# A change to a kernel

A Trainium2 kernel in raw Bass. Each change is traced through the code before it is run; then its result is given, and at the end why.

## The inputs

From the reference program:

~~~python
kernel_name = 'mk_conv_preact_d2_conv_nchw512_r2_0f2770'
~~~

The reference program's inputs, by name, type and shape:

~~~text
x: float32 [2, 256, 32, 32]
L0_conv_norm_w: float32 [256]
L0_conv_norm_b: float32 [256]
L0_conv_in_proj_w: float32 [1024, 256]
L0_conv_conv_w: float32 [512, 1, 4]
L0_conv_conv_b: float32 [512]
L0_conv_x_proj_w: float32 [48, 512]
L0_conv_dt_proj_w: float32 [512, 16]
L0_conv_dt_proj_b: float32 [512]
L0_conv_A_log: float32 [512, 16]
L0_conv_D: float32 [512]
L0_conv_out_proj_w: float32 [256, 512]
L1_conv_qkv_w: float32 [768, 256]
L1_conv_dw_w: float32 [768, 1, 5, 5]
L1_conv_pw_w: float32 [96, 8, 8]
L1_conv_proj_w: float32 [256, 512]
L1_conv_bn_gamma: float32 [256]
L1_conv_bn_beta: float32 [256]
L1_conv_bn_mean: float32 [256]
L1_conv_bn_var: float32 [256]
~~~

## The kernel

This version passes the check below. Parts that the changes do not touch are left out, as marked.

~~~python
import itertools
from contextlib import ExitStack
import concourse.bass as bass
from concourse import mybir
ALU = mybir.AluOpType
ACT = mybir.ActivationFunctionType
F32 = mybir.dt.float32
BF16 = mybir.dt.bfloat16
P = 128
B = 2
C = 256
CT = C // P
HW = 32
L = HW * HW
HALF = 512
DI = 512
# ... lines 17 to 20 left out
KC = 4
# ... lines 22 to 24 left out
QN = 4
# ... lines 26 to 29 left out
HD = 8
PATCH_W = 4
EDGE = 2
AROWS = HW // 2 + EDGE
ACOLS = HW // PATCH_W + 1
# ... lines 35 to 42 left out
PADW = HW + 4
# ... lines 44 to 51 left out
def mamba_attention_kernel(nc, a, out):
    with ExitStack() as ctx:
# ... lines 54 to 57 left out
        X = sb("X", [P, B, CT, L])[:, :, :, :]
        arena = sb("arena", [P, 20480])
        mid = sb("mid", [P, 20608])
        def view(t, at, *shape):
# ... lines 62 to 66 left out
            return t[:, at:at + n].rearrange(pat, **dict(zip(names, shape)))
        XG = X
        SQ = view(arena, 0, B, CT, L)
        RS = view(arena, 8192, B, L)
        XDB = view(arena, 16384, B, HALF)
# ... lines 72 to 74 left out
        XC = view(mid, 0, NG, L)
# ... lines 76 to 87 left out
        PATCH = tuple(view(arena, 8 * AREA * s, 2, PATCH_W, AROWS, ACOLS) for s in range(2))
# ... lines 89 to 91 left out
        TAPW = view(arena, 18560, GROUPS, ROWBLOCKS, 2, PATCH_W)
# ... lines 93 to 101 left out
        QR = (view(mid, 4096, 4, L), view(mid, 16512, 4, L))
# ... lines 103 to 117 left out
        FOLDED = ((win_rest[:, 0:C], win_rest[:, C:]), (view(mid, 0, 4, C)[:, 0], view(mid, 0, 4, C)[:, 1]),
# ... lines 119 to 143 left out
        APROD = sb("APROD", [P, HW, HW])
        PS = ctx.enter_context(nc.psum_tensor("PS", [P, 8, HALF], F32))
        def pair(k):
            return PS[:, 2 * k:2 * k + 2, :].rearrange("p a b -> p (a b)")
        def bank(k, c):
            return PS[:, 2 * k + c, :]
# ... lines 150 to 166 left out
        def tapped(t, q):
            at = taps_at + HD * HD * t + q
            step = list(wpr_flat.ap[0])
            return bass.AP(wpr_flat.tensor, at, [step, [1, PATCH_W], [1, WINDOW]])
# ... lines 171 to 185 left out
        def project_bank(v):
            return bank(0, v % 2)
# ... lines 188 to 223 left out
        names = """ld_dwq pwq_rd tap_rd mx_ps mq_rd ld_x_b0 ld_x_b1 ld_cst ld_cols ld_win ld_xp ld_dtw ld_taps st_taps ld_mix ld_pw ld_tap ld_w1 ld_x1 ld_c0 ld_c1 ld_dt0 ld_dt1 ld_dt2 ld_dt3 ld_sel ld_wo ld_g0 ld_g1 ld_g2 ld_g3 st_d0 st_d1 st_d2 ld_q0 ld_q1 ld_q2 raw_rd inv_rd inv_ps wpr_rd c_st dt_st0 dt_st1 dt_st2 dt_st3 dt_st4 dt_st5 dt_st6 dt_st7 cleared
# ... lines 225 to 231 left out
            tap_mv wt_rd cv_ps cv_rd vk_ps ks_rd ksum_rd vkb_rd vkt_rd gw_ps gw_rd den_ps den_ln den_rd bc_ps o_rd pr_ps pr_rd st_out""".split()
        S = {n: sem(n) for n in names}
# ... lines 234 to 240 left out
        PAIR_USERS = ("z0 x6 V3 z1 xd1 z4 tr5 tr6 y0".split(),
# ... lines 242 to 244 left out
        LEFT_BY_HEAD = (("ln_lnv", 4), ("ln_lnv", 2), ("ld_cst", 16), ("ln_cent", 4))
        def pair_of(what, i):
            return next(k for k, users in enumerate(PAIR_USERS) if f"{what}{i}" in users)
        def freed(what, i):
            k = pair_of(what, i)
            at = PAIR_USERS[k].index(f"{what}{i}")
            if at == 0:
                name, value = LEFT_BY_HEAD[k]
                return S[name], value
            last = PAIR_USERS[k][at - 1]
# ... lines 255 to 269 left out
        def _(sp):
# ... lines 271 to 274 left out
            sp.wait_ge(S["cleared"], 3)
# ... lines 276 to 279 left out
            sp.wait_ge(S["cleared"], 4)
# ... lines 281 to 284 left out
            def spread_weights():
                sp.wait_ge(S["ld_taps"], 16 * QT)
                for t in range(QT):
                    for c in range(2):
                        for y in range(2):
                            sp.dma_start(tap_rows[c, t * P:(t + 1) * P, PATCH_W * y:PATCH_W * y + PATCH_W, :], tapped(t, HD * y + PATCH_W * c)).then_inc(S["st_taps"], 16)
# ... lines 291 to 294 left out
            def load_dt(k, g, n, two):
                b, h = divmod(k, 2)
                tiles = slice(2 * two, 2 * two + 2)
# ... lines 298 to 305 left out
            def store_c(b):
                sp.wait_ge(S["xd_rd"], 2 * b + 2)
                for c in range(2):
                    sp.dma_start(c_rows[b][:, c * HALF:(c + 1) * HALF], XDB[64 * c + R + NS:64 * c + XD, b, :]).then_inc(S["c_st"], 16)
# ... lines 310 to 344 left out
            for q in range(QN * STEPS):
                s, part = divmod(q, QN)
                k = s // DT_
                for half, g, n, two in spread.get(q, ()):
                    sp.wait_ge(S["da_rd"], q)
                    if half == 2 and g == 0:
                        sp.wait_ge(S["u_ps"], STEPS // 2)
                    if half == 3 and g == 1:
                        sp.wait_ge(S["u_ps"], STEPS)
                    if half == 3 and g >= 2:
                        sp.wait_ge(S["y_rd"], 2 * DT_)
                    load_dt(half, g, n, two)
                if part == 0 and s % DT_ == 2 and 0 < k < STEPS // DT_ - 1:
                    sp.wait_ge(S["g_rd"], DT_ * k)
                    load_c(k + 1)
                if q == QN * (STEPS * 3 // 4 + 2):
                    sp.wait_ge(S["da_rd"], QN * STEPS * 3 // 4)
                    sp.dma_start(WOUT[:, :, :], a["wout"].rearrange("(t p) n -> p t n", p=P)).then_inc(S["ld_wo"], 16)
            sp.wait_ge(S["u_ps"], 2 * STEPS)
            sp.dma_start(WPR, a["wpr"].rearrange("(t p) n -> p t n", p=P)).then_inc(S["ld_w1"], 16)
            sp.wait_ge(S["y_ps"], STEPS)
            sp.dma_start(WQ, a["wq"].rearrange("(t p) n -> p t n", p=P)).then_inc(S["ld_w1"], 16)
            for b in range(B):
                sp.dma_start(X[:, b], a["x"][b].rearrange("(t p) l -> p t l", p=P)).then_inc(S["ld_x1"], 16)
            sp.dma_start(DWQ, a["dw"][0:P]).then_inc(S["ld_dwq"], 16)
            sp.dma_start(PWQ, a["pw"][0:P]).then_inc(S["ld_dwq"], 16)
            def load_taps(n):
                t = ORDER[n]
                if n:
                    sp.wait_ge(S["tap_mv"], 2 * n)
                for c in range(2):
                    sp.dma_start(TAPR[64 * c:64 * c + 64], tap_rows[c, t * P:(t + 1) * P].rearrange("(g i) r m -> (i r) g m", i=HD)).then_inc(S["ld_tap"], 16)
            def take_patches(k, half):
                n, b = MADE[k]
                slot, use = slot_of(k)
                sp.wait_ge(st_patch[slot], 16 * use + 16)
                if n >= 2:
                    sp.wait_ge(S["cv_ps"], CHUNKS * (n - 2) + 2 * half + 2)
                for c in range(2):
                    rows = patch_rows[k, c:c + P * 8 * AREA].rearrange("(g r m) -> r g m", g=GROUPS, m=AREA)
                    sp.dma_start(TAKEN[n % 2][64 * c:64 * c + 64, 8 * half:8 * half + 8, b, :], rows[:, 8 * half:8 * half + 8, :]).then_inc(ld_taken[2 * (n % 2) + half], 16)
            def store_q(q):
                n, j = divmod(q, CHUNKS)
                sp.wait_ge(S["cv_rd"], q + 1)
                for pp in range(2):
                    rows = slice(GROUPS * (2 * j + pp), GROUPS * (2 * j + pp) + GROUPS)
                    for b in range(B):
                        at = (2 * pp + b) * P
                        sp.dma_start(QR[b][rows, 2 + ORDER[n], :], TMP[q % 3][:, at:at + P]).then_inc(ld_q[q % 3], 16)
            sp.wait_ge(S["st_taps"], 16 * QT * 4)
            load_taps(0)
            for k in (0, 1, 3):
                take_patches(k, 0)
                take_patches(k, 1)
            load_taps(1)
            take_patches(4, 0)
            take_patches(4, 1)
            for n in range(2, CONVS):
                one, two = MADE.index((n, 0)), MADE.index((n, 1))
                take_patches(one, 0)
                take_patches(two, 0)
                load_taps(n)
                take_patches(one, 1)
                take_patches(two, 1)
            for j in range(CHUNKS):
# ... lines 410 to 416 stand in the diff
        def _(pool):
            pool.memset(EPSC[:, :], EPS).then_inc(S["cleared"], 1)
            pool.memset(EPSA[:, :], EPS_ATT).then_inc(S["cleared"], 1)
            pool.memset(DTW[:, :], 0.0).then_inc(S["cleared"], 1)
            pool.memset(wpr_flat[:, 0:QT * HD * HD], 0.0).then_inc(S["cleared"], 1)
            pool.memset(XDB[:, :, :], 1.0).then_inc(S["cleared"], 1)
            pool.wait_ge(S["ld_cst"], 16)
            pool.wait_ge(S["ld_cols"], 16)
            pool.tensor_tensor(DIAGD, IDENT.unsqueeze(1).broadcast_to([P, DT_, P]),
                               DD.unsqueeze(2).broadcast_to([P, DT_, P]), ALU.mult).then_inc(S["diagd_rd"], 1)
            def times_x(e):
                pool.wait_ge(S["xc_rd"], e + 1)
                pool.wait_ge(S["dt_rd"], e + 1)
                if e >= 2:
                    pool.wait_ge(S["dxt_ps"], e - 1)
                pool.tensor_tensor(DXB[:, e % 2], dt(e), XC[:, e], ALU.mult).then_inc(S["dx_rd"], 1)
            for e in range(NG):
                times_x(e)
            pool.wait_ge(S["dxt_ps"], NG - 1)
            pool.memset(mid[:, 16384 + HALF:16384 + HALF + 1], 0.0).then_inc(S["zero_d"], 1)
            for s in range(STEPS):
                b, h, nq, g = step_of(s)
                k = s // DT_
                pool.wait_ge(S["scan_rd"], 2 * s + 2)
                if h == 0:
                    pool.tensor_copy(CARRY[:, DT_ * b + g, nq, :], HB[s % 4][:, :, HALF - 1]).then_inc(S["kept"], 1)
                    pool.wait_ge(S["kept"], NQ * DT_ * b + DT_ * nq + g + 1)
                pool.wait_ge(ld_crow[k % 2], 16 * QN * (k // 2 + 1))
                pool.tensor_tensor(HB[s % 4], HB[s % 4], CROW[:, k % 2:k % 2 + 1, :].broadcast_to([P, QN, HALF]), ALU.mult).then_inc(S["g_rd"], 1)
            pool.wait_ge(S["u_ps"], 2 * STEPS)
            pool.wait_ge(S["scan_rd"], 2 * STEPS)
            pool.wait_ge(S["y_ps"], STEPS)
            def place_taps(n):
                pool.wait_ge(S["ld_tap"], 32 * (n + 1))
                if n:
                    pool.wait_ge(S["wt_rd"], 2 * ROWBLOCKS * n)
                rows = TAPR[:, :, 0:2 * ROWBLOCKS * HD - PATCH_W].rearrange("p g (k x) -> p g k x", x=PATCH_W)[:, :, ::2, :]
                for y in range(2):
                    pool.tensor_copy(TAPW[:, :, :, 1 - y, ::-1], rows[:, :, y::2, :]).then_inc(S["tap_mv"], 1)
            def mix_taps(h):
                n, half = divmod(h, 2)
                t = ORDER[n]
                shape = [P, 8, HD, HD]
                pool.wait_ge(S["tap_mv"], 2 * n + 2)
                pool.wait_ge(S["ld_pw"], 32)
                if h >= 2:
                    pool.wait_ge(S["cv_ps"], 2 * (h - 1))
                for y in range(ROWBLOCKS):
                    pool.tensor_tensor(WCONV[h % 2][:, :, y], TAPW[:, 8 * half:8 * half + 8, y].rearrange("p g y x -> p g (y x)").unsqueeze(2).broadcast_to(shape),
                                       PWR[:, GROUPS * t + 8 * half:GROUPS * t + 8 * half + 8, :].unsqueeze(3).broadcast_to(shape), ALU.mult).then_inc(S["wt_rd"], 1)
            place_taps(0)
            mix_taps(0)
            mix_taps(1)
            pool.wait_ge(S["op_ps"], UNITS)
            edges = arena[:, 0:2 * 8 * AREA]
            by_pixel = edges.rearrange("p (k a b) -> p k a b", a=AROWS, b=ACOLS)
            for row in (0, AROWS - 1):
                pool.memset(by_pixel[:, :, row, :], 0.0).then_inc(S["pad_zero"], 1)
            by_row = edges.rearrange("p (k x a b) -> p k x a b", x=PATCH_W, a=AROWS, b=ACOLS)
            pool.memset(by_row[:, :, 0:2, 1:AROWS - 1, 0], 0.0).then_inc(S["pad_zero"], 1)
            pool.memset(by_row[:, :, 2:4, 1:AROWS - 1, ACOLS - 1], 0.0).then_inc(S["pad_zero"], 1)
            for part in (PADQ[:, 0:EDGE, :], PADQ[:, PADW - EDGE:, :], PADQ[:, EDGE:PADW - EDGE, 0:EDGE], PADQ[:, EDGE:PADW - EDGE, PADW - EDGE:]):
                pool.memset(part, 0.0).then_inc(S["pad_zero"], 1)
            pool.wait_ge(S["ld_dwq"], 32)
# ... lines 481 to 488 left out
        def _(act):
            act.dma_start(COLS[:, :], a["cols"]).then_inc(S["ld_cols"], 16)
            act.dma_start(cst[:, :, :], a["cst"]).then_inc(S["ld_cst"], 16)
# ... lines 492 to 494 left out
            act.wait_ge(S["cleared"], 2)
            def group_rstd(n):
                ph, b = divmod(n, B)
                cols = slice(CT * b, CT * b + CT)
# ... lines 499 to 502 left out
            def squares(b, c):
                part = slice(c * HALF, (c + 1) * HALF)
                for t in range(CT):
                    act.wait_ge(S["ln_cent"], 4 * b + 2 * c + t + 1)
                    act.activation(SQ[:, b, t, part], XG[:, b, t, part], ACT.Square).then_inc(S["ln_sq"], 1)
# ... lines 508 to 513 left out
            def pixel_affine(b, c):
                for t in range(CT):
                    part = XG[:, b, t, c * HALF:(c + 1) * HALF]
                    act.wait_ge(S["ln_mul"], 4 * b + 2 * c + t + 1)
                    act.activation(part, part, ACT.Identity, bias=NB[:, t:t + 1], scale=NW[:, t:t + 1]).then_inc(S["ln_aff"], 1)
            def out_rstd(u):
                part = slice(2 * u, 2 * u + 2)
                act.wait_ge(S["on_stat"], 2 * u + 2)
                act.activation(RSO[:, part], MVO[:, part, 1], ACT.Ln, bias=EPSC[:, :]).then_inc(S["on_lnv"], 1)
                act.wait_ge(S["on_lnv"], u + 1)
                act.activation(RSO[:, part], RSO[:, part], ACT.Exp, scale=-0.5).then_inc(S["on_rstd"], 1)
# ... lines 525 to 546 left out
            def take_xdbl(b):
                act.wait_ge(S["xd_ps"], b + 1)
                act.wait_ge(S["cleared"], 5)
                for c in range(2):
                    rows = slice(64 * c, 64 * c + XD)
                    act.activation(XDB[rows, b], bank(pair_of("xd", b), 0)[rows, :], ACT.Copy).then_inc(S["xd_rd"], 1)
# ... lines 553 to 636 left out
            def decay(q):
# ... lines 638 to 645 left out
                for i in (2 * p, 2 * p + 1):
                    at, first = (i - 2 * p) * HALF, 0 if h else i % 2
                    act.activation(DECAY[q % 3][:, at + first:at + HALF], DTR[2 * b + h][g][:, i, first:HALF], ACT.Exp,
# ... lines 649 to 678 left out
            def take_qkv(k):
                n, b = MADE[k]
                act.wait_ge(S["qkv_ps"], k + 1)
                src = pair(qkv_pair(k)).rearrange("p (a y b x) -> p y x a b", y=2, b=HW // PATCH_W, x=PATCH_W)
                if n == CONVS:
# ... lines 684 to 687 left out
                    for r in range(0, HW, HD):
                        act.activation(PADQ[:, EDGE + r:EDGE + r + HD, EDGE:EDGE + HW], pair(qkv_pair(k))[:, r * HW:(r + HD) * HW].rearrange("p (y x) -> p y x", x=HW), ACT.Copy).then_inc(S["pad_rd"], 1)
                    inner = PADQ[:, EDGE:EDGE + HW, EDGE:EDGE + HW].rearrange("p (a y) (b x) -> p y x a b", y=2, x=PATCH_W)
                    act.wait_ge(S["pad_rd"], 4 * k + 4)
                    q = QR[b][:, ORDER[n]].rearrange("p (y x a b) -> p y x a b", y=2, x=PATCH_W, b=HW // PATCH_W)
# ... lines 693 to 712 left out
                if is_q(n):
                    q = QR[b][:, ORDER[n]].rearrange("p (y x a b) -> p y x a b", y=2, x=PATCH_W, b=HW // PATCH_W)
# ... lines 715 to 729 left out
            def take_conv(q):
                n, j = divmod(q, CHUNKS)
                e = PIXEL_USES.index(q)
                act.wait_ge(S["tr_ps"], e + 1)
                if n >= 2:
                    act.wait_ge(S["vk_ps"], 4)
                src = bank(2, e % 2).rearrange("p (b c r) -> p b c r", b=B, r=HD)
                cols = slice(32 * j, 32 * j + 32)
                if ORDER[n] < 4:
                    act.activation(KT[:, :, 1, :, cols].rearrange("p b r c -> p b c r"), src, ACT.Relu).then_inc(S["kv_rd"], 1)
                else:
                    act.activation(VT[:, :, 1, :, j, 0:32].rearrange("p b r c -> p b c r"), src, ACT.Copy).then_inc(S["kv_rd"], 1)
            def take_mix(b):
                act.wait_ge(S["mx_ps"], b + 1)
                src = pair(0).rearrange("p (a y b x) -> p y x a b", y=2, b=HW // PATCH_W, x=PATCH_W)
                q = QR[b][:, 2 + ORDER[CONVS]].rearrange("p (y x a b) -> p y x a b", y=2, x=PATCH_W, b=HW // PATCH_W)
                for y in range(2):
                    act.activation(q[:, y], src[:, y], ACT.Relu).then_inc(S["mq_rd"], 1)
            def folded(s):
                b, w = group_of(s)
                act.wait_ge(S["gw_ps"], s + 1)
                if w % 2:
                    act.wait_ge(S["qkv_ps"], B * QT)
                act.activation(FOLDED[w][b], bank(3, s % 2)[:, 0:C], ACT.Copy).then_inc(S["gw_rd"], 1)
            def reciprocal(a):
                act.wait_ge(S["den_ps"], a + 1)
                if a:
                    act.wait_ge(S["bc_ps"], 2 * a)
                act.activation(DEN, den_bank(a), ACT.Ln, bias=EPSA[:, :]).then_inc(S["den_ln"], 1)
                act.wait_ge(S["den_ln"], a + 1)
                act.activation(DEN, DEN, ACT.Exp, scale=-1.0).then_inc(S["den_rd"], 1)
            def act_steps(steps):
                for what, i in steps:
                    if what == "qkv":
                        take_qkv(i)
                    elif what == "raw":
                        take_raw(*i)
                    elif what == "mix":
                        take_mix(i)
                    elif what == "fold":
                        folded(i)
                    elif what == "den":
                        reciprocal(i)
            take_qkv(0)
            take_qkv(1)
            group_rstd(3)
            take_raw(0, 0)
            take_raw(0, 1)
            take_raw(1, 0)
            take_raw(1, 1)
            take_qkv(2)
            take_qkv(3)
            take_raw(3, 0)
            take_raw(3, 1)
            take_qkv(4)
            act.preload_act_table_set(LN_EXP)
            take_raw(4, 0)
            take_raw(4, 1)
            take_qkv(5)
            folded(0)
            take_qkv(6)
            for n in range(CONVS):
                for j in range(CHUNKS):
                    q = CHUNKS * n + j
                    if q - 1 in PIXEL_USES:
                        take_conv(q - 1)
                    act_steps(after(n, j))
# ... lines 797 to 803 stand in the diff
                pe.matmul(bank(GN_PAIR[ph][b], 0)[:, 0:CT], GRP8, MV[:, CT * b:CT * b + CT, 0], start=True, stop=True).then_inc(S["gn_mu_ps"], 1)
            def group_var(n):
                ph, b = divmod(n, B)
                pe.wait_ge(S["gn_v"], n + 1)
                pe.matmul(bank(GN_PAIR[ph][b], 1)[:, 0:CT], GRP8, GV[:, CT * b:CT * b + CT], start=True, stop=True).then_inc(S["gn_var_ps"], 1)
            def pixel_mean(b, c):
                pe.wait_ge(S["in_out"], 6 if b else 2 * c + 2)
                for t in range(CT):
                    mm = pe.matmul(bank(MEAN_PAIR[b], c), ONES, XG[:, b, t, c * HALF:(c + 1) * HALF], start=(t == 0), stop=(t == CT - 1))
                mm.then_inc(S["ln_mu_ps"], 1)
            def pixel_var(b, c):
                pe.wait_ge(S["ln_sq"], 4 * b + 2 * c + 2)
# ... lines 816 to 823 stand in the diff
            group_var(1)
            pe.wait_ge(S["gn_rstd"], 1)
            pixel_var(0, 0)
            pixel_var(0, 1)
            pe.wait_ge(S["gn_rstd"], 2)
            pixel_mean(1, 0)
            pixel_mean(1, 1)
            def project_in(what, e):
                b, m = divmod(e, DT_)
                pe.wait_ge(*freed(what, e))
                at = m * P if what == "x" else DI + m * P
                for c in range(2):
                    pe.wait_ge(S["ln_out"], 4 * b + 2 * c + 2)
                    for t in range(CT):
                        mm = pe.matmul(bank(pair_of(what, e), c), WIN[:, t, at:at + P], XG[:, b, t, c * HALF:(c + 1) * HALF], start=(t == 0), stop=(t == CT - 1))
                mm.then_inc(S["xi_ps" if what == "x" else "zi_ps"], 1)
            def xdbl(b, t):
                if t == 0:
                    pe.wait_ge(*freed("xd", b))
                pe.wait_ge(S["xc_rd"], DT_ * b + t + 1)
                for c in range(2):
                    mm = pe.matmul(bank(pair_of("xd", b), 0)[64 * c:64 * c + XD, :], XPW[:, t, :], XC[:, DT_ * b + t, c * HALF:(c + 1) * HALF],
                                   start=(t == 0), stop=(t == DT_ - 1))
                if t == DT_ - 1:
                    mm.then_inc(S["xd_ps"], 1)
            def b_by_time(b):
                pe.wait_ge(S["xd_rd"], 2 * b + 2)
                for j in range(BLK):
                    c, at = j // 4 * 64, j % 4 * P
                    mm = pe.matmul(bank(pair_of("xd", b), j // 4)[:, j % 4 * NS:(j % 4 + 1) * NS], XDB[c:c + 64, b, at:at + P], IDENT[c:c + 64, c + R:c + R + NS], start=True, stop=True)
                mm.then_inc(S["bt_ps"], 1)
            def dt_preact(e):
                b, g = divmod(e, DT_)
                pe.wait_ge(S["xd_rd"], 2 * b + 2)
                pe.wait_ge(*freed("V", e))
                for c in range(2):
                    rows = slice(64 * c, 64 * c + 64)
                    mm = pe.matmul(bank(pair_of("V", e), c), DTW[rows, g * P:(g + 1) * P], XDB[rows, b, :], start=True, stop=True)
                mm.then_inc(S["v_ps"], 1)
            def dx_by_time(e):
                pe.wait_ge(S["dx_rd"], e + 1)
                pe.wait_ge(*freed("tr", e))
                for j in range(BLK):
                    mm = pe.transpose(bank(pair_of("tr", e), j // 4)[:, (j % 4) * P:(j % 4 + 1) * P], DXB[:, e % 2, j * P:(j + 1) * P], IDENT)
                mm.then_inc(S["dxt_ps"], 1)
            def rates_by_four():
                pe.wait_ge(*freed("rates", 0))
                pe.wait_ge(S["rate_rd"], 1)
                for i in range(QN):
                    for n in range(QN):
                        to = bank(pair_of("rates", 0), 0)[32 * n:32 * n + 32, NS * i:NS * i + NS].rearrange("p (g n) -> p g n", g=DT_)
                        mm = pe.matmul(to, IDENT[:, 32 * i:32 * i + 32], RATES.rearrange("p g (q n) -> p g n q", n=QN)[:, :, n, :], start=True, stop=True)
                mm.then_inc(S["quad_ps"], 1)
            def late_rates_by_four():
                pe.wait_ge(*freed("halves", 0))
                pe.wait_ge(S["rate_rd"], B)
                for i in range(QN):
                    for n in range(QN):
                        to = bank(pair_of("halves", 0), 0)[32 * n:32 * n + 32, NS * i:NS * i + NS].rearrange("p (g n) -> p g n", g=DT_)
                        mm = pe.matmul(to, IDENT[:, 32 * i:32 * i + 32], RATES1.rearrange("p g (q n) -> p g n q", n=QN)[:, :, n, :], start=True, stop=True)
                mm.then_inc(S["quad_ps"], 1)
            pe.wait_ge(S["ld_win"], 16)
            project_in("x", 0)
# ... lines 887 to 946 left out
            def state_sum(s, c):
                b, h, nq, g = step_of(s)
                at = c * HALF // 2
                part = slice(at, at + HALF // 2)
# ... lines 951 to 955 left out
                if nq == 1 + c:
                    for i in range(QN):
                        pe.matmul(PS[32 * i:32 * i + 32, g, part], DIAGD[:, g, 32 * i:32 * i + 32], XC[:, DT_ * b + g, h * HALF + at:h * HALF + at + HALF // 2],
                                  start=False, stop=False)
                for i in range(QN):
                    mm = pe.matmul(PS[32 * i:32 * i + 32, g, part], SUMQ[:, :], HB[s % 4][:, i, part], start=(nq == 0 and c == 0), stop=(nq == NQ - 1 and c == 1))
# ... lines 962 to 979 left out
            def out_proj(u):
                b, i = divmod(u, BLK // 2)
                pe.wait_ge(S["y_rd"], (BLOCKS if b else B) * DT_)
                for k in range(2):
                    at = (2 * i + k) * P
                    for t in range(DT_):
                        mm = pe.matmul(unit_bank(u)[:, k * C:k * C + C], XC[:, DT_ * b + t, at:at + P], WOUT[:, t, :], start=(t == 0), stop=(t == DT_ - 1))
                mm.then_inc(S["op_ps"], 1)
            def out_back(u):
# ... lines 989 to 997 left out
                for k in range(2):
                    for t in range(CT):
                        at = (2 * (i % 2) + k) * P
                        mm = pe.transpose(back_bank(c, t)[:, at:at + P], XOP[:, u, k, t * P:(t + 1) * P], IDENT)
# ... lines 1002 to 1027 left out
            def raw_by_pixel(k, half):
# ... lines 1029 to 1034 left out
                for j in range(4):
                    at = (4 * half + j) * P
                    mm = pe.transpose(bank(2, e % 2)[:, j * P:(j + 1) * P], RAW[i % 2][:, at:at + P], IDENT)
# ... lines 1038 to 1046 left out
            def conv(q):
# ... lines 1048 to 1057 left out
                for pp in range(2):
                    for y in range(ROWBLOCKS):
                        for g in range(2):
                            at = 4 * j + 2 * pp + g
                            rows = TAKEN[n % 2][:, at, :, :].rearrange("p b (a x) -> p b a x", x=ACOLS)[:, :, y:y + HW // 2, 0:HW // PATCH_W]
                            w = WCONV[half][:, at % 8, y].rearrange("p o r -> p (o r)")
                            mm = pe.matmul(bank(1, q % 2)[64 * g:64 * g + 64, 256 * pp:256 * pp + 256], w, rows, start=(y == 0), stop=(y == ROWBLOCKS - 1))
                mm.then_inc(S["cv_ps"], 1)
            def states(s):
                b, k = s % 2, s // 2 % 2
                n = s // 4 * 2 + 1
                if k == 0:
                    pe.wait_ge(S["kv_rd"], PIXEL_USES.index((MADE.index((n, b)), 1)) + 1)
                else:
                    pe.wait_ge(S["kv_rd"], PIXEL_USES.index(CHUNKS * n + CHUNKS - 1) + 1)
                if s == 0:
                    pe.wait_ge(S["gn_ln"], 2 * B)
                elif s == 1:
                    pe.wait_ge(S["wpr_rd"], 1)
                if s >= 2:
                    pe.wait_ge(S["gw_rd"], s - 1)
                for j in range(BLK):
                    for c in range(QN):
                        mm = pe.matmul(bank(3, s % 2)[32 * c:32 * c + 32, 0:33], KT[:, b, k, j, 32 * c:32 * c + 32], VT[:, b, k, j, c, :], start=(j == 0), stop=(j == BLK - 1))
                mm.then_inc(S["vk_ps"], 1)
            def fold(s):
                b, w = group_of(s)
                pe.wait_ge(S["vkt_rd"], s + 1)
                pe.wait_ge(S["ks_rd"], s + 1)
                pe.wait_ge(S["wpr_rd"], 1)
                pe.matmul(bank(3, s % 2)[:, 0:C], VKT[s % 2], WPR[:, w, :], start=True, stop=True).then_inc(S["gw_ps"], 1)
            def denominators(a):
                w = a // 2 + a % 2 * 2
                pe.wait_ge(S["ksum_rd"], 2 * a + 2)
                if a == 0:
                    pe.wait_ge(S["pad_rd"], 4 * B * QT)
                else:
                    pe.wait_ge(S["o_rd"], 4 * a)
                if a == 3:
                    pe.wait_ge(S["cv_rd"], CHUNKS * CONVS)
                if w < 2:
                    pe.wait_ge(S["q_rd"], 8 * w + 8)
                elif w == 2:
                    pe.wait_ge(S["mq_rd"], 2 * B)
                else:
                    for slot in range(3):
                        pe.wait_ge(ld_q[slot], stored(slot, CHUNKS * CONVS))
                for b in range(B):
                    for c in range(2):
                        at = 64 * b + 32 * c
                        mm = pe.matmul(den_bank(a)[at:at + 32, :], KSUM[:, (2 * a + b) % 6], QR[b][:, w, c * HALF:(c + 1) * HALF], start=True, stop=True)
                mm.then_inc(S["den_ps"], 1)
            def mix(b):
                pe.wait_ge(S["tap_rd"], TAPN * (b + 1))
                pe.wait_ge(S["pwq_rd"], 1)
                if b:
                    pe.wait_ge(S["mq_rd"], 2)
                else:
                    pe.wait_ge(S["o_rd"], 4)
                for c in range(2):
                    mm = pe.matmul(bank(0, c), GRP8, QR[b][:, 2, c * HALF:(c + 1) * HALF], start=True, stop=True)
                mm.then_inc(S["mx_ps"], 1)
            def spread(i):
                a, b = divmod(i, B)
                pe.wait_ge(S["den_rd"], a + 1)
                if a == 3:
                    pe.wait_ge(S["gw_rd"], 8)
                    if b:
                        pe.wait_ge(S["kv_rd"], len(PIXEL_USES))
                elif b:
                    pe.wait_ge(S["o_rd"], 4 * a + 2)
                for c in range(2):
                    at = 64 * b + 32 * c
                    mm = pe.matmul(spread_bank(a, b, c), SPREAD[at:at + 32, :], DEN[at:at + 32, :], start=True, stop=True)
# ... lines 1132 to 1147 stand in the diff
                pe.wait_ge(S["gn_out"], CT * (b + 1))
                if k < 2:
                    pe.wait_ge(S["op_rd"], UNITS // 2 + 2 * k + 2)
                if k >= 2:
                    pe.wait_ge(S["pad_rd"], 4 * pair_before(k) + 4)
                    pe.wait_ge(S["raw_rd"], sum(i <= pair_before(k) for i in RAWS))
                for c in range(2):
                    for u in range(CT):
                        mm = pe.matmul(bank(qkv_pair(k), c), WQ[:, u, t * P:(t + 1) * P], XG2[:, b, u, c * HALF:(c + 1) * HALF], start=(u == 0), stop=(u == CT - 1))
                mm.then_inc(S["qkv_ps"], 1)
            def pe_steps(steps):
                for what, i in steps:
                    if what == "qkv":
                        qkv(i)
                    elif what == "raw":
                        raw_by_pixel(*i)
                    elif what == "states":
                        states(i)
                    elif what == "mix":
                        mix(i)
                    elif what == "fold":
                        fold(i)
                    elif what == "den":
                        denominators(i)
                    elif what == "spread":
                        spread(i)
                    elif what == "project":
                        project(i)
            qkv(0)
            out_back(7)
            qkv(1)
            group_mean(3)
            pe.wait_ge(S["x1_rd"], 2 * B * CT)
            raw_by_pixel(0, 0)
            raw_by_pixel(0, 1)
            group_var(3)
            qkv(2)
            raw_by_pixel(1, 0)
            raw_by_pixel(1, 1)
            qkv(3)
            states(0)
            pe.wait_ge(S["inv_rd"], CT)
            for m in range(CT):
                mm = pe.matmul(bank(3, 1)[:, m * P:(m + 1) * P], INVB[:, m], IDENT, start=True, stop=True)
            mm.then_inc(S["inv_ps"], 1)
            qkv(4)
            raw_by_pixel(3, 0)
            raw_by_pixel(3, 1)
            qkv(5)
            raw_by_pixel(4, 0)
            raw_by_pixel(4, 1)
            fold(0)
            qkv(6)
            states(1)
            for n in range(CONVS):
                for j in range(CHUNKS):
                    q = CHUNKS * n + j
                    conv(q)
                    if q - 1 in PIXEL_USES:
                        conv_by_pixel(q - 1)
                    pe_steps(after(n, j))
            pe_steps(LAST)
        @block.vector
        def _(dve):
# ... lines 1212 to 1216 left out
            def group_deviation(n):
                ph, b = divmod(n, B)
                cols = slice(CT * b, CT * b + CT)
# ... lines 1220 to 1226 left out
                dve.tensor_tensor(GV[:, cols], GV[:, cols], MV[:, cols, 1], ALU.add).then_inc(S["gn_v"], 1)
            def apply_first(c):
                dve.wait_ge(S["gn_rstd"], 1)
                for t in range(CT):
                    part = X[:, 0, t, c * HALF:(c + 1) * HALF]
                    dve.tensor_scalar(part, part, GM[:, t:t + 1], GR[:, t:t + 1], ALU.subtract, ALU.mult).then_inc(S["in_pre"], 1)
                for t in range(CT):
                    part = XG[:, 0, t, c * HALF:(c + 1) * HALF]
                    dve.wait_ge(S["in_pre"], 2 * c + t + 1)
                    dve.tensor_scalar(part, part, CLAMP, -CLAMP, ALU.min, ALU.max).then_inc(S["in_out"], 1)
# ... lines 1237 to 1242 left out
            def pixel_center(b, c):
                dve.wait_ge(S["ln_mu_ps"], 2 * b + c + 1)
                for t in range(CT):
                    part = XG[:, b, t, c * HALF:(c + 1) * HALF]
                    dve.tensor_tensor(part, part, bank(MEAN_PAIR[b], c), ALU.subtract).then_inc(S["ln_cent"], 1)
# ... lines 1248 to 1255 left out
            def pixel_scale(b, c):
                dve.wait_ge(S["ln_rstd"], 2 * b + c + 1)
                dve.wait_ge(S["ln_cent"], 4 * b + 2 * c + 2)
                for t in range(CT):
                    part = XG[:, b, t, c * HALF:(c + 1) * HALF]
                    dve.tensor_tensor(part, part, RS[:, b, c * HALF:(c + 1) * HALF], ALU.mult).then_inc(S["ln_mul"], 1)
            def pixel_clamp(b, c):
                for t in range(CT):
                    part = XG[:, b, t, c * HALF:(c + 1) * HALF]
                    dve.wait_ge(S["ln_aff"], 4 * b + 2 * c + t + 1)
                    dve.tensor_scalar(part, part, CLAMP, -CLAMP, ALU.min, ALU.max).then_inc(S["ln_out"], 1)
# ... lines 1267 to 1269 left out
            dve.wait_ge(S["ld_cst"], 16)
# ... lines 1271 to 1289 left out
            def convolve(e):
# ... lines 1291 to 1293 left out
                for k in range(KC - 1):
                    if k:
                        dve.wait_ge(S["c1_self"], (KC - 2) * e + k)
                    part = XC[:, e, KC - 1 - k:]
                    dve.scalar_tensor_tensor(out=part, in0=x[:, 0:L - KC + 1 + k], scalar=CW[:, m, k:k + 1], in1=part,
                                             op0=ALU.mult, op1=ALU.add).then_inc(S["c1_rd" if k == KC - 2 else "c1_self"], 1)
# ... lines 1300 to 1329 left out
            def scan(s, p):
# ... lines 1331 to 1344 left out
                if h:
                    dve.wait_ge(S["kept"], NQ * DT_ * b + DT_ * nq + g + 1)
                    first, second = (CARRY[:, DT_ * b + g, nq, 2 * p + r:2 * p + r + 1] for r in range(2))
                    dve.tensor_tensor_scan(HB[s % 4][:, 2 * p, :], DECAY[q % 3][:, 0:HALF], bank(2 + p, 0), first, ALU.mult, ALU.add)
                    dve.tensor_tensor_scan(HB[s % 4][:, 2 * p + 1, :], DECAY[q % 3][:, HALF:], bank(2 + p, 1), second, ALU.mult, ALU.add).then_inc(S["scan_rd"], 1)
                else:
                    if b and p + 2 * nq * DT_ + 2 * g < 3:
                        dve.wait_ge(S["zero_again"], p + 2 * g + 1)
                    dve.tensor_tensor_scan(HB[s % 4][:, 2 * p:2 * p + 2, :].rearrange("p g l -> p (g l)"), DECAY[q % 3], pair(2 + p), 0.0, ALU.mult, ALU.add).then_inc(S["scan_rd"], 1)
# ... lines 1354 to 1356 left out
            def gate(s):
# ... lines 1358 to 1360 left out
                part = slice(h * HALF, (h + 1) * HALF)
                dve.tensor_tensor(XC[:, DT_ * b + g, part], PS[:, g, :], SZ[:, DT_ * b + g, part], ALU.mult).then_inc(S["y_rd"], 1)
# ... lines 1363 to 1391 left out
            def out_add(b, c):
                part = slice(c * HALF, (c + 1) * HALF)
                dve.wait_ge(S["bk_ps"], 4 * b + 2 * c + 2)
                dve.wait_ge(S["ld_x1"], 32)
                for t in range(CT):
                    dve.tensor_tensor(X[:, b, t, part], back_bank(c, t), X[:, b, t, part], ALU.add).then_inc(S["x1_rd"], 1)
# ... lines 1398 to 1412 left out
            out_norm(0)
            clamp_output(2)
            out_norm(1)
            out_stats(2)
            clamp_output(3)
            out_stats(3)
            out_norm(2)
            out_add(0, 0)
            out_norm(3)
            out_sums(0, 0)
            clamp_output(4)
            out_stats(4)
            out_add(0, 1)
            out_sums(0, 1)
            out_norm(4)
            clamp_output(5)
            out_stats(5)
            group_deviation(2)
            out_norm(5)
            clamp_output(6)
            out_stats(6)
            group_apply(2)
            out_add(1, 0)
            out_norm(6)
            out_sums(1, 0)
            clamp_output(7)
            out_stats(7)
            dve.memset(VT.rearrange("p b k r q c -> p (b k r q) c")[:, :, 32:33], 1.0).then_inc(S["one_set"], 1)
            out_norm(7)
            out_add(1, 1)
            out_sums(1, 1)
            group_deviation(3)
            group_apply(3)
            dve.wait_ge(S["bn_ln"], 2)
            dve.tensor_tensor(INV[:, :], INV[:, :], BNG, ALU.mult).then_inc(S["bn_self"], 1)
            dve.wait_ge(S["bn_self"], 1)
            dve.tensor_tensor(SHF[:, :], BNM, INV[:, :], ALU.mult).then_inc(S["bn_self"], 1)
            dve.wait_ge(S["bn_self"], 2)
            dve.tensor_tensor(SHF[:, :], BNB, SHF[:, :], ALU.subtract).then_inc(S["bn_rd"], 1)
            dve.wait_ge(S["bn_rd"], 1)
            def take_states(s):
                dve.wait_ge(S["vk_ps"], s + 1)
                w = s % 4
                dve.tensor_copy(KS[:, w:w + 1], bank(3, s % 2)[:, 32:33]).then_inc(S["ks_rd"], 1)
                if s >= 2:
                    dve.wait_ge(S["vkt_rd"], s - 1)
                dve.transpose(VKB[s % 2], bank(3, s % 2)[:, 0:32]).then_inc(S["vkb_rd"], 1)
                dve.wait_ge(S["vkb_rd"], s + 1)
                if s >= 2:
                    dve.wait_ge(S["gw_ps"], s - 1)
                dve.tensor_tensor(VKT[s % 2].rearrange("p (q c) -> p q c", q=QN), VKB[s % 2].unsqueeze(1).broadcast_to([P, QN, 32]),
                                  MASK.rearrange("p (q c) -> p q c", q=QN), ALU.mult).then_inc(S["vkt_rd"], 1)
                dve.wait_ge(S["ks_rd"], s + 1)
                if s >= 6:
                    dve.wait_ge(S["den_ps"], 1)
                dve.tensor_scalar(KSUM[:, s % 6], HEADS, KS[:, w:w + 1], None, ALU.mult).then_inc(S["ksum_rd"], 1)
            def divide(i):
                a, b = divmod(i, B)
                w = a // 2 + a % 2 * 2
                dve.wait_ge(S["bc_ps"], i + 1)
                for c in range(2):
                    part = QR[b][:, w, c * HALF:(c + 1) * HALF]
                    dve.tensor_tensor(part, part, spread_bank(a, b, c), ALU.mult).then_inc(S["o_rd"], 1)
# ... lines 1476 to 1485 stand in the diff
                if q >= 3 and is_q((q - 3) // CHUNKS):
                    dve.wait_ge(ld_q[q % 3], stored(q % 3, q - 2))
                elif q >= 3:
                    dve.wait_ge(S["tr_ps"], PIXEL_USES.index(q - 3) + 1)
                if is_q(n):
                    dve.tensor_scalar(TMP[q % 3], bank(1, q % 2), 0.0, None, ALU.max).then_inc(S["cv_rd"], 1)
                else:
                    dve.tensor_copy(TMP[q % 3], bank(1, q % 2)).then_inc(S["cv_rd"], 1)
            def tap(t):
                b, i = divmod(t, TAPN)
                acc = QR[b][:, 2].rearrange("p (y x) -> p y x", x=HW)
                near = PADQ[:, i // 5:i // 5 + HW, i % 5:i % 5 + HW]
                if i == 0:
                    dve.wait_ge(S["pad_rd"], 4 * MADE.index((CONVS, b)) + 4)
                    dve.wait_ge(S["ld_dwq"], 32)
                    dve.tensor_scalar(acc, near, DWQ[:, 0:1], None, ALU.mult).then_inc(S["tap_rd"], 1)
                else:
                    dve.wait_ge(S["tap_rd"], t)
                    dve.scalar_tensor_tensor(out=acc, in0=near, scalar=DWQ[:, i:i + 1], in1=acc, op0=ALU.mult, op1=ALU.add).then_inc(S["tap_rd"], 1)
            done = itertools.count()
            def dve_steps(steps):
                for what, i in steps:
                    if what == "taps":
                        for _ in range(i):
                            tap(next(done))
                    if what == "states":
                        take_states(i)
                    elif what == "spread":
                        divide(i)
                    elif what == "project":
                        add_projected(i)
            for m in range(CT):
                dve.tensor_scalar(INVB[:, m], ONES, INV[:, m:m + 1], float(C), ALU.mult, ALU.mult).then_inc(S["inv_rd"], 1)
            for b in range(B):
                for t in range(CT):
                    dve.tensor_scalar(X[:, b, t], X[:, b, t], SHF[:, t:t + 1], None, ALU.add).then_inc(S["bn_rd"], 1)
            for _ in range(4):
                tap(next(done))
            take_states(0)
            dve.wait_ge(S["inv_ps"], 1)
            dve.tensor_tensor(WPR, WPR, bank(3, 1)[:, 0:C].unsqueeze(1).broadcast_to([P, 4, C]), ALU.mult).then_inc(S["wpr_rd"], 1)
            for _ in range(6):
                tap(next(done))
            take_states(1)
            for _ in range(4):
                tap(next(done))
            dve.wait_ge(S["bn_rd"], 1 + B * CT)
            for n in range(CONVS):
                for j in range(CHUNKS):
                    take_chunk(CHUNKS * n + j)
                    dve_steps(after(n, j))
            dve_steps(LAST)
def constants():
    import numpy as np
    p = np.arange(P)
    same_head = (p[:, None] // HD == p[None, :] // HD).astype(np.float32)
    cst = np.zeros((P, 5, P), np.float32)
    cst[:, 0] = same_head / HD
    cst[:, 1] = 1.0 / C
    cst[:, 2] = np.eye(P, dtype=np.float32)
    cst[:, 3] = same_head
    cst[:, 4] = (p[:, None] % 32 == p[None, :] // HD).astype(np.float32)
    sumq = (p[:, None] % 32 == np.arange(32)[None, :]).astype(np.float32)
    heads = (p[:, None] // HD == np.arange(32)[None, :]).astype(np.float32)
    return cst, np.concatenate([sumq, heads], axis=1), np.zeros((1, 16), np.float32)
def kernel(**inputs):
# ... lines 1552 to 1582 left out
    return r.results[0]["out_0"].reshape(B, C, HW, HW)
~~~

## The check

Each version is built for the chip and then run in the instruction-level simulator with its race detector on. The run must end, and the outputs must be finite and agree with the reference within bounds. A version can fail by a data race, a semaphore race, a deadlock, NaN or inf, wrong values, a read of memory that it has not written, or a refusal by the build. The simulator fills memory that was never written with NaN and refuses most reads of bytes that still belong to an earlier tile. The race detector takes semaphore waits and drains, with what follows from them, as order. Queue order serves between TensorE's matmuls and transposes, except in the row-tile case below; on another engine it does not order a compute instruction's write after an earlier compute instruction's read, whatever the distance. It also counts as data races, when nothing orders them, two engines on one PSUM bank and 32-partition quadrant, reads included; two matmuls from different row tiles of one tiling mode into one bank and quadrant; and two Pool instructions in which different Q7 cores both read or both write the same 16 partitions, the cores being counted from each operand's start partition. A wait on an engine's compute instruction covers its earlier compute instructions. Most reads of SBUF or PSUM bytes last written under another tensor's name are refused, padding included.

## Change 1, to the kernel above

~~~diff
--- before.py
+++ after.py
@@ -410,7 +410,7 @@
                 store_q(4 * CHUNKS + j)
             for b in range(B):
                 for m in range(CT):
-                    sp.wait_ge(S["pr_rd"], 8 + 4 * b + 2 + m + 1)
+                    sp.wait_ge(S["pr_rd"], 8 + 4 * b + 2 + m + 1 + b * m)
                     sp.dma_start(out[b, m * P:(m + 1) * P, :], X[:, b, m]).then_inc(S["st_out"], 16)
             sp.wait_ge(S["st_out"], 16 * B * CT)
         @block.gpsimd
@@ -797,7 +797,6 @@
             act_steps(LAST)
         @block.tensor
         def _(pe):
-            pe.wait_ge(S["ld_cst"], 16)
             def group_mean(n):
                 ph, b = divmod(n, B)
                 pe.wait_ge(S["gn_stat"], CT * (n + 1))
@@ -816,8 +815,15 @@
                 for t in range(CT):
                     mm = pe.matmul(bank(VAR_PAIR[b], c), ONES, SQ[:, b, t, c * HALF:(c + 1) * HALF], start=(t == 0), stop=(t == CT - 1))
                 mm.then_inc(S["ln_var_ps"], 1)
+            def products_of_ones(n):
+                for _ in range(n):
+                    pe.matmul(bank(2, 0), XDB[:, 0, 0:P], XDB[:, 0, :], start=True, stop=True)
+            pe.wait_ge(S["cleared"], 5)
+            products_of_ones(4)
+            pe.wait_ge(S["ld_cst"], 16)
             group_mean(0)
             group_var(0)
+            products_of_ones(2)
             pixel_mean(0, 0)
             group_mean(1)
             pixel_mean(0, 1)
@@ -1132,16 +1138,20 @@
                 mm.then_inc(S["bc_ps"], 1)
             def project(v):
                 p, b, c, m = projected(v)
+                pieces = 2 if v == 15 else 1
                 if v == 0:
                     pe.wait_ge(S["o_rd"], 12)
                 elif v >= 2:
                     pe.wait_ge(S["pr_rd"], v - 1)
-                for k in range(2):
-                    w = p + 2 * k
-                    pe.wait_ge(S["o_rd"], 8 * p + 4 * k + 2 * b + c + 1)
-                    pe.wait_ge(S["gw_rd"], 4 * p + 2 * k + 2)
-                    mm = pe.matmul(project_bank(v), FOLDED[w][b][:, m * P:(m + 1) * P], QR[b][:, w, c * HALF:(c + 1) * HALF], start=(k == 0), stop=(k == 1))
-                mm.then_inc(S["pr_ps"], 1)
+                size = HALF // pieces
+                for piece in range(pieces):
+                    for k in range(2):
+                        w = p + 2 * k
+                        at = c * HALF + piece * size
+                        pe.wait_ge(S["o_rd"], 8 * p + 4 * k + 2 * b + c + 1)
+                        pe.wait_ge(S["gw_rd"], 4 * p + 2 * k + 2)
+                        mm = pe.matmul((bank(1, 1) if piece else project_bank(v))[:, piece * size:piece * size + size], FOLDED[w][b][:, m * P:(m + 1) * P], QR[b][:, w, at:at + size], start=(k == 0), stop=(k == 1))
+                    mm.then_inc(S["pr_ps"], 1)
             def qkv(k):
                 n, b = MADE[k]
                 t = ORDER[n]
@@ -1476,10 +1486,14 @@
             def add_projected(v):
                 p, b, c, m = projected(v)
                 part = X[:, b, m].rearrange("p (a y b x) -> p y x a b", y=2, b=HW // PATCH_W, x=PATCH_W)[:, c]
-                dve.wait_ge(S["pr_ps"], v + 1)
                 if p:
                     dve.wait_ge(S["pr_rd"], v - 7)
-                dve.tensor_tensor(part, project_bank(v).rearrange("p (x a b) -> p x a b", x=PATCH_W, b=HW // PATCH_W), part, ALU.add).then_inc(S["pr_rd"], 1)
+                pieces = 2 if v == 15 else 1
+                for piece in range(pieces):
+                    xs = slice(piece * PATCH_W // pieces, (piece + 1) * PATCH_W // pieces)
+                    dve.wait_ge(S["pr_ps"], v + 1 + piece)
+                    from_bank = (bank(1, 1) if piece else project_bank(v)).rearrange("p (x a b) -> p x a b", x=PATCH_W, b=HW // PATCH_W)
+                    dve.tensor_tensor(part[:, xs], from_bank[:, xs], part[:, xs], ALU.add).then_inc(S["pr_rd"], 1)
             def take_chunk(q):
                 n = q // CHUNKS
                 dve.wait_ge(S["cv_ps"], q + 1)
~~~

### Trace

1. The hunks, in order.
- SP store: the wait on `pr_rd` gains `+ b * m`.
- PE head: the wait on `ld_cst` is removed.
- PE: new `products_of_ones` reads `XDB[:, 0]` and writes `bank(2, 0)`. It runs four times after a wait `cleared >= 5`. The `ld_cst` wait follows, and two more products come after `group_var(0)`.
- PE `project`: v = 15 is cut into two pieces of 256 columns. Piece 1 goes to `bank(1, 1)`, and `pr_ps` gains one increment.
- DVE `add_projected`: the same cut, waits on `pr_ps` of 16 and 17, and one more `pr_rd` increment.

2. Is `cst` still guarded on PE? `pe.wait_ge(S["ld_cst"], 16)` now stands directly before `group_mean(0)`, the first reader of `GRP8`. The four products in front of it read only `XDB`. The two functions defined in between issue nothing where they are defined.

3. Are the operands of the products written and legal? `pool.memset(XDB[:, :, :], 1.0).then_inc(S["cleared"], 1)` is the fifth increment of `cleared`. All five come from Pool, so a value of 5 needs all of them. The write goes through `arena`, and so does the read. The stationary operand is [128, 128] fp32. The moving operand is [128, 512], and the output is 512 fp32, one bank. Each element is 128.0, which is finite. `start=True, stop=True` leaves no group open.

4. Who overwrites `XDB` later? `take_xdbl(b)` writes it after `act.wait_ge(S["xd_ps"], b + 1)`. That increment sits on a matmul later in the PE queue than all six products, and a wait on an engine's compute instruction covers its earlier compute instructions. `XDB` starts at 16384. `SQ` spans 0 to 4096 and `RS` 8192 to 10240, so neither head-phase view overlaps it.

5. Can the new wait deadlock? The five Pool memsets come before any Pool wait, so `cleared` reaches 5 unconditionally.

6. Who else uses `bank(2, 0)`, PSUM bank 4, in the head? The first four products precede every other PE instruction. The two later ones follow `group_mean(0)`, which writes `bank(GN_PAIR[0][0], 0)`, and `group_var(0)`, which writes bank 1 of that pair. Suspicion: if `GN_PAIR[0][0]` were 2, the products would overwrite the means. `group_var(0)` waits `gn_v >= 1`, incremented at the end of `group_deviation(0)` on DVE, which covers the earlier DVE instructions.

7. Printed evidence on pair 2: `LEFT_BY_HEAD = (("ln_lnv", 4), ("ln_lnv", 2), ("ld_cst", 16), ("ln_cent", 4))`. For pairs 0, 1 and 3 the first user waits on a layer-norm reader. For pair 2 it waits only on `ld_cst`, so in the passing code no head reader of pair 2 has to be waited for. The first user of pair 2 is a PE matmul or transpose behind `freed`, later in the queue. The values of `GN_PAIR`, `MEAN_PAIR` and `VAR_PAIR` are left out. The products use the full 128-row tile, so queue order serves against later PE writes, and DVE or ACT readers wait on those later matmuls.

8. The index map of `project`. `projected` is left out. The old wait `8 + 4*b + 2 + m + 1` equals v + 1 for v = 8p + 4b + 2c + m with p = 1, c = 1, and the wait `pr_rd >= v - 7` names v − 8, the same tile at p = 0. Under that map v = 15 is p = 1, b = 1, c = 1, m = 1, the last projection.

9. Semaphore counts. `pr_ps` reaches v + 1 for v = 0 to 14, then 16 after piece 0 and 17 after piece 1. DVE waits `v + 1 + piece`, which is 1 at v = 0, 8 at v = 7, then 16 and 17. `pr_rd` ends at 17. PE waits `pr_rd >= v - 1`, at most 14, and DVE waits `v - 7`, at most 8. All of these lie below the added increment. SP waits 11, 12, 15 and, for b = m = 1, 16 + 1 = 17, which names the second piece. Each semaphore has a single incrementing engine.

10. Data mapping of the pieces. With c = 1 and size = 256, piece 0 has at = 512 and writes `project_bank(15)` = `bank(0, 1)`, columns 0 to 256. Piece 1 has at = 768 and writes `bank(1, 1)`, columns 256 to 512. On DVE the bank is viewed as x = 4, a = 16, b = 8, with x outermost and 128 columns per x. `xs` = 0:2 covers columns 0 to 256, and `xs` = 2:4 covers 256 to 512. `part` has axes p, x, a, b after `[:, c]`, so `part[:, xs]` picks the same x. The unwritten halves of the two banks are not read. The two adds touch disjoint elements of `X`, and each has one PSUM input.

11. Accumulation. Each piece runs k = 0 with `start` and k = 1 with `stop`, back to back. The Trainium skill, "PSUM — Partial Sum Buffer", states that a first matmul clears the written bits of its whole bank on the 32-partition quadrants it writes and leaves the data. The two groups sit in different banks, so neither clears the other.

12. Bank conflict in `bank(0, 1)`? Piece 0 writes it after `pr_rd >= 14`, which covers the read of v = 13, the previous user with odd v. DVE reads it after `pr_ps >= 16` while PE writes bank 3, a different bank. v = 14 is read from `bank(0, 0)`.

13. Is `bank(1, 1)` free when piece 1 writes it? Printed users include `conv(q)` for odd q, read by DVE in `take_chunk`, and possibly `spread_bank`, `den_bank` or `qkv_pair`, whose definitions are left out.
- Waits at v = 15: `o_rd >= 8 + 0 + 2 + 1 + 1 = 12` for k = 0 and 16 for k = 1. Both are passed in piece 0, before piece 1 starts.
- `divide` runs for i = 0 to 7 with two increments each, so 16 is the last. It covers every read of a spread bank and every earlier DVE instruction.
- `denominators(3)` waits `cv_rd >= CHUNKS * CONVS`. It precedes `spread(7)` through `den_ps` and `den_rd`, and `divide(7)` follows through `bc_ps`. All conv reads are therefore ordered.
- The ACT read of `den_bank(3)` precedes `den_rd` = 4, in the same chain. That wait also covers earlier ACT reads; `pad_rd >= 4 * B * QT` in `denominators(0)` covers the qkv banks.

14. Row tiles in `bank(1, 1)`. If `spread(7)` wrote that bank from a 32-row tile, its completion is signalled by `bc_ps` and carried to PE by `o_rd >= 16`. Nothing writes the bank after v = 15.

15. Weighing. Counts, slices and groups of the split agree, and no printed line shows an unordered access. The riskiest new accesses are two. The write of piece 1 into `bank(1, 1)` is closed by `pe.wait_ge(S["o_rd"], 8 * p + 4 * k + 2 * b + c + 1)` at 16. The two mid-head products into `bank(2, 0)` rest on the entry `("ld_cst", 16)` of `LEFT_BY_HEAD`, with the pair tables unseen. The forecast is a pass.

Verdict before the run: it passes the check (chance of passing: 85 in 100).

### Result

The version passed the check.

## Why change 1 passed

A near version failed with a data race:

~~~text
PsumBankConflict: PSUM bank conflict (core 0): DVE READ(PS) and the earlier PE WRITE(PS) both use PSUM bank 1, partitions 0-31, and nothing orders them: the earlier instruction is PE instruction #5822 and engine DVE is only synchronized with PE instructions through #5820.
Prior Instruction I-8879 :  PE Matmult wait:S[gw_rd]>=8 out=[dt.float32@PS_set+768:[[4096, 128], [1, 256]]] in=[dt.float32@mid_set+20352:[[20608, 128], [1, 256]], dt.float32@mid_set+896:[[20608, 128], [1, 128]]] start_tensor_calc=False stop_tensor_calc=True tile_size=(128, 128) tile_position=(0, 0)  update:S[pr_ps]++1
[cut]
~~~

From that version to this one:

~~~diff
--- before.py
+++ after.py
@@ -1151,5 +1151,5 @@
                         pe.wait_ge(S["o_rd"], 8 * p + 4 * k + 2 * b + c + 1)
                         pe.wait_ge(S["gw_rd"], 4 * p + 2 * k + 2)
-                        mm = pe.matmul(project_bank(v)[:, piece * size:piece * size + size], FOLDED[w][b][:, m * P:(m + 1) * P], QR[b][:, w, at:at + size], start=(k == 0), stop=(k == 1))
+                        mm = pe.matmul((bank(1, 1) if piece else project_bank(v))[:, piece * size:piece * size + size], FOLDED[w][b][:, m * P:(m + 1) * P], QR[b][:, w, at:at + size], start=(k == 0), stop=(k == 1))
                     mm.then_inc(S["pr_ps"], 1)
             def qkv(k):
@@ -1487,5 +1487,4 @@
                 p, b, c, m = projected(v)
                 part = X[:, b, m].rearrange("p (a y b x) -> p y x a b", y=2, b=HW // PATCH_W, x=PATCH_W)[:, c]
-                from_bank = project_bank(v).rearrange("p (x a b) -> p x a b", x=PATCH_W, b=HW // PATCH_W)
                 if p:
                     dve.wait_ge(S["pr_rd"], v - 7)
@@ -1494,4 +1493,5 @@
                     xs = slice(piece * PATCH_W // pieces, (piece + 1) * PATCH_W // pieces)
                     dve.wait_ge(S["pr_ps"], v + 1 + piece)
+                    from_bank = (bank(1, 1) if piece else project_bank(v)).rearrange("p (x a b) -> p x a b", x=PATCH_W, b=HW // PATCH_W)
                     dve.tensor_tensor(part[:, xs], from_bank[:, xs], part[:, xs], ALU.add).then_inc(S["pr_rd"], 1)
             def take_chunk(q):
~~~

The split of v = 15 is the fragile place. DVE adds piece 0 after `pr_ps >= 16`, while PE may still be writing piece 1. The deciding rule comes from the check and from the Trainium skill, "PSUM — Partial Sum Buffer": two engines may not use one bank and quadrant unordered, even on disjoint columns. The selector `(bank(1, 1) if piece else project_bank(v))` keeps it: piece 0 sits in bank 1, piece 1 in bank 3.

The near version wrote both pieces to `project_bank(v)`. In its message I-8879 writes `PS_set+768`, which is bank 1, column 256, 256 wide. It reads `mid_set+20352` = 16512 + 3·1024 + 768, that is `QR[1][:, 3]` at 768, with stop set and a `pr_ps` increment: the k = 1 matmul of piece 1. DVE was synchronized only through #5820, two PE instructions before #5822. The DVE read is not printed; it is likely the add of piece 0.

Bank 3 is free by then: the wait on `o_rd` reaches 16 during piece 0 and covers earlier DVE instructions. The last store waits `pr_rd >= 17`, the add of piece 1. No run with the old value 16 there is shown, and no chip run is shown.

The trace in hindsight. The forecast was right. Step 12 decided it: DVE reads bank 1 while PE writes bank 3; step 13 closed bank 3 with `o_rd` at 16.

Step 2 is false in "The two functions defined in between": there are five, `group_mean`, `group_var`, `pixel_mean`, `pixel_var` and `products_of_ones`. Its conclusion stands.

Step 7 rested on left-out pair tables, step 8 on the left-out `projected`, steps 13 and 14 on `LAST`, the bank helpers and parts of `take_qkv`. The near message supports step 8: `gw_rd >= 8` gives p = 1, and offset 20352 gives b = 1, c = 1. The pass settles, for the simulator, that the products into `bank(2, 0)` meet no unordered reader.

To carry over. When a matmul output is split so that another engine reads the first piece while PE writes the second, check that the pieces lie in different PSUM banks or quadrants and that the borrowed bank's earlier readers are covered by a wait. Recount every later wait on the semaphores that gain an increment.
